# A change to a kernel

A Trainium2 kernel in Tile for eight cores. Each change is traced through the code before it is run; then its result is given, and at the end why.

## The inputs

From the reference program:

~~~python
kernel_name = 'mk_decoder_preln_d1_seqx_r4_38d478'
~~~

The reference program's inputs, by name, type and shape, before any split over the cores:

~~~text
x: bfloat16 [4, 512, 512]
ctx_1024: bfloat16 [4, 512, 256]
L0_attn_W_DKV_w: bfloat16 [128, 512]
L0_attn_W_DKV_b: bfloat16 [128]
L0_attn_W_UK_w: bfloat16 [2048, 128]
L0_attn_W_UK_b: bfloat16 [2048]
L0_attn_W_UV_w: bfloat16 [2048, 128]
L0_attn_W_UV_b: bfloat16 [2048]
L0_attn_W_KR_w: bfloat16 [64, 128]
L0_attn_W_KR_b: bfloat16 [64]
L0_attn_W_DQ_w: bfloat16 [384, 512]
L0_attn_W_DQ_b: bfloat16 [384]
L0_attn_W_UQ_w: bfloat16 [2048, 384]
L0_attn_W_UQ_b: bfloat16 [2048]
L0_attn_W_QR_w: bfloat16 [64, 128]
L0_attn_W_QR_b: bfloat16 [64]
L0_attn_W_O_w: bfloat16 [512, 2048]
L0_attn_W_O_b: bfloat16 [512]
L0_xattn_Wq: bfloat16 [128, 256]
L0_xattn_bq: bfloat16 [128]
L0_xattn_Wk: bfloat16 [128, 256]
L0_xattn_bk: bfloat16 [128]
L0_ffn_router_w: bfloat16 [8, 512]
L0_ffn_wg: bfloat16 [8, 512, 352]
L0_ffn_wu: bfloat16 [8, 512, 352]
L0_ffn_wd: bfloat16 [8, 352, 512]
L0_ffn_sg: bfloat16 [512, 704]
L0_ffn_su: bfloat16 [512, 704]
L0_ffn_sd: bfloat16 [704, 512]
~~~

## The kernel

This version passes the check below.

~~~python
import concourse.bass as bass
import concourse.tile as tile
from concourse import mybir
F32 = mybir.dt.float32
BF = mybir.dt.bfloat16
F16 = mybir.dt.float16
F32R = mybir.dt.float32r
ALU = mybir.AluOpType
ACT = mybir.ActivationFunctionType
AX = mybir.AxisListType
ALL8 = ("core_a", "core_b", "hbm")
BATCH = ("core_a", "core_b")
NH = 16
E, H = 8, 352
HS = 704
def input_shard_spec():
    return {
        "x": (BATCH, None, None),
        "ctx_1024": (BATCH, None, None),
        "L0_attn_W_UV_w": (ALL8, None),
        "L0_attn_W_UV_b": (ALL8,),
        "L0_attn_W_O_w": (None, ALL8),
    }
def kernel(tc, ins, outs):
    nc = tc.nc
    out = outs[0]
    I = {k.replace("L0_attn_", "").replace("L0_xattn_", "x").replace("L0_ffn_", "f"): v for k, v in ins.items()}
    from contextlib import ExitStack
    with ExitStack() as es:
        es.enter_context(nc.allow_non_contiguous_dma(reason="small bias columns"))
        sb = es.enter_context(tc.sbuf_pool(name="sb", bufs=1))
        wk = es.enter_context(tc.sbuf_pool(name="wk", bufs=2))
        ps = es.enter_context(tc.psum_pool(name="ps", bufs=2))
        off_pe = nc.tensor.snap((nc.tensor.partition_id() % 2) * 256)
        half_pl = nc.gpsimd.snap(nc.gpsimd.partition_id() % 2)
        wuq = sb.tile([128, NH, 384], BF, name="wuq", tag="wq")
        wuk = sb.tile([128, NH, 128], BF, name="wuk", tag="wuk")
        wuv = sb.tile([128, 2, 128], BF, name="wuv")
        wo = sb.tile([128, 4, 256], BF, name="wo")
        bq = sb.tile([128, NH], BF, name="bq")
        bv = sb.tile([128, 2], BF, name="bv")
        xraw = sb.tile([128, 4, 512], BF, name="xraw", tag="r4a")
        ctx = sb.tile([128, 4, 256], BF, name="ctx", tag="ctx")
        wdkv = sb.tile([128, 512], BF, name="wdkv")
        wdq = sb.tile([128, 3, 512], BF, name="wdq", tag="wdq")
        xbb = sb.tile([128, 2], BF, name="xbb")
        bo = sb.tile([128, 512], BF, name="bo")
        xwq = sb.tile([128, 256], BF, name="xwq")
        xwk = sb.tile([128, 256], BF, name="xwk")
        rw = sb.tile([8, 512], BF, name="rw")
        def pcol(v):
            return v[:].rearrange("(c p) -> p c", p=128)
        UQ = I["W_UQ_w"][:, :].rearrange("(h p) c -> p h c", p=128)
        UK = I["W_UK_w"][:, :].rearrange("(h p) c -> p h c", p=128)
        X = I["x"][0, :, :].rearrange("(t p) d -> p t d", p=128)
        bcol = sb.tile([128, 8], F32, name="bcol")
        nc.sync.dma_start(out=xraw[:, 0:2], in_=X[:, 0:2])
        nc.sync.dma_start(out=xraw[:, 2:4], in_=X[:, 2:4])
        nc.gpsimd.dma_start(out=bcol[:, 0:1], in_=pcol(I["W_DKV_b"]))
        nc.gpsimd.dma_start(out=bcol[:, 1:4], in_=pcol(I["W_DQ_b"]))
        nc.sync.dma_start(out=wdkv[:], in_=I["W_DKV_w"][:, :])
        nc.sync.dma_start(out=wdq[:], in_=I["W_DQ_w"][:, :].rearrange("(c p) d -> p c d", p=128))
        nc.sync.dma_start(out=wuk[:, 0:4], in_=UK[:, 0:4])
        nc.scalar.dma_start(out=bq[:], in_=pcol(I["W_UQ_b"]))
        nc.sync.dma_start(out=wuq[:, 0:4], in_=UQ[:, 0:4])
        nc.scalar.dma_start(out=bv[:], in_=pcol(I["W_UV_b"]))
        nc.sync.dma_start(out=wuk[:, 4:16], in_=UK[:, 4:16])
        nc.sync.dma_start(out=wo[:], in_=I["W_O_w"][:, :].rearrange("(c p) d -> p c d", p=128))
        nc.sync.dma_start(out=wuv[:], in_=I["W_UV_w"][:, :].rearrange("(h p) c -> p h c", p=128))
        nc.sync.dma_start(out=wuq[:, 4:8], in_=UQ[:, 4:8])
        nc.sync.dma_start(out=wuq[:, 8:12], in_=UQ[:, 8:12])
        nc.sync.dma_start(out=wuq[:, 12:16], in_=UQ[:, 12:16])
        nc.sync.dma_start(out=bo[:], in_=I["W_O_b"][:].partition_broadcast(128))
        nc.sync.dma_start(out=ctx[:], in_=I["ctx_1024"][0, :, :].rearrange("(t p) d -> p t d", p=128))
        nc.sync.dma_start(out=xwq[:], in_=I["xWq"][:, :])
        nc.sync.dma_start(out=xwk[:], in_=I["xWk"][:, :])
        nc.sync.dma_start(out=xbb[:, 0:1], in_=pcol(I["xbq"]))
        nc.sync.dma_start(out=xbb[:, 1:2], in_=pcol(I["xbk"]))
        nc.sync.dma_start(out=rw[:], in_=I["frouter_w"][:, :])
        sg = sb.tile([128, 4, HS], BF, name="sg")
        su = sb.tile([128, 4, HS], BF, name="su")
        sd = sb.tile([128, 6, 512], BF, name="sd")
        nc.sync.dma_start(out=sg[:], in_=I["fsg"][:, :].rearrange("(c p) h -> p c h", p=128))
        nc.sync.dma_start(out=su[:], in_=I["fsu"][:, :].rearrange("(c p) h -> p c h", p=128))
        nc.sync.dma_start(out=sd[:, 0:5, :], in_=I["fsd"][0:640, :].rearrange("(c p) d -> p c d", p=128))
        nc.sync.dma_start(out=sd[0:64, 5, :], in_=I["fsd"][640:704, :])
        EW = 2 * 4 * H + 3 * 512
        we = {}
        def load_expert(e, tag):
            w = sb.tile([128, EW], BF, name=f"we{e}", tag=tag)
            nc.sync.dma_start(out=w[:, 0:4 * H].rearrange("p (c h) -> p c h", c=4), in_=I["fwg"][e].rearrange("(c p) h -> p c h", p=128))
            nc.sync.dma_start(out=w[:, 4 * H:8 * H].rearrange("p (c h) -> p c h", c=4), in_=I["fwu"][e].rearrange("(c p) h -> p c h", p=128))
            nc.sync.dma_start(out=w[:, 8 * H:8 * H + 1024].rearrange("p (c d) -> p c d", c=2), in_=I["fwd"][e, 0:256, :].rearrange("(c p) d -> p c d", p=128))
            nc.sync.dma_start(out=w[0:96, 8 * H + 1024:], in_=I["fwd"][e, 256:352, :])
            we[e] = w
        for e in range(E - 1):
            load_expert(e, f"we{e}")
        idf = sb.tile([128, 128], F32, name="idf")
        nc.gpsimd.memset(idf[:], 0.0)
        nc.gpsimd.affine_select(out=idf[:], in_=idf[:], compare_op=ALU.not_equal, fill=1.0, base=0,
                                pattern=[[-1, 128]], channel_multiplier=1)
        idb = sb.tile([128, 128], BF, name="idb")
        idh = sb.tile([128, 128], F16, name="idh")
        ones = sb.tile([128, 128], F16, name="ones")
        nc.gpsimd.memset(ones[:], 1.0)
        nhalf = sb.tile([128, 4], F32, name="nhalf")
        nc.gpsimd.memset(nhalf[:], -0.5)
        def p_s():
            return ps.tile([128, 2, 512], F32, name="p_s", tag="s", bufs=2)
        def p_a():
            return ps.tile([128, 512], F32, name="p_a", tag="a", bufs=3)
        def p_ab():
            return ps.tile([128, 1024], BF, name="p_ab", tag="a", bufs=3)
        def p_t(dt):
            return ps.tile([128, 1024], dt, name="p_t", tag="t", bufs=1)
        mm = nc.tensor.matmul
        G8 = [list(range(8))]
        def ln_stats(srcs, name):
            nt = len(srcs)
            mv = sb.tile([128, nt, 2], F32, name=name + "_mv")
            ve = sb.tile([128, nt], F32, name=name + "_ve")
            rs = sb.tile([128, nt], F32, name=name + "_rs")
            for _ in ln_steps(srcs, mv, ve, rs):
                pass
            return mv, rs
        def ln_steps(srcs, mv, ve, rs):
            nt = len(srcs)
            for t, src in enumerate(srcs):
                st = wk.tile([128, 6], F32, name="bnst", bufs=4)
                nc.vector.bn_stats(out=st[:], in_=src)
                yield
                nc.vector.bn_aggr(out=mv[:, t, :], in_=st[:])
                yield
            nc.vector.tensor_scalar_add(ve[:], mv[:, :, 1], 1e-5)
            yield
            nc.gpsimd.tensor_tensor(out=rs[:], in0=ve[:], in1=nhalf[:, 0:nt], op=ALU.pow)
            yield
        def ln_begin(src, name):
            mv = sb.tile([128, 1, 2], F32, name=name + "_mv")
            ve = sb.tile([128, 1], F32, name=name + "_ve")
            rs = sb.tile([128, 1], F32, name=name + "_rs")
            return mv, rs, ln_steps([src], mv, ve, rs)
        ET = mybir.EngineType
        tiles = {}
        wdkvT = sb.tile([128, 4, 128], F32R, name="wdkvT", tag="wdkvT")
        wdqT = sb.tile([128, 4, 384], F32R, name="wdqT", tag="wdqT")
        xT = sb.tile([128, 4, 512], F32R, name="xT", tag="xT")
        cqT = sb.tile([128, 3, 256], F32R, name="cqT")
        ckvT = sb.tile([128, 512], F32R, name="ckvT")
        ckv = sb.tile([128, 4, 128], F16, name="ckv")
        qbs = sb.tile([128, NH], F32, name="qbs")
        scale = 1.0 / (128.0 ** 0.5)
        def st_wdkvT():
            pt = p_t(BF)
            for c in range(4):
                nc.tensor.transpose(pt[:, c * 128:(c + 1) * 128], wdkv[:, c * 128:(c + 1) * 128], idb[:])
            nc.scalar.copy(wdkvT[:].rearrange("p c k -> p (c k)"), pt[:, 0:512])
        def st_wdqT(g):
            pt = ps.tile([128, 2048], BF, name="p_w", tag="s", bufs=2)
            for k in range(2):
                for j in range(3):
                    c = g * 2 + k
                    nc.tensor.transpose(pt[:, (k * 3 + j) * 128:(k * 3 + j + 1) * 128], wdq[:, j, c * 128:(c + 1) * 128], idb[:])
            nc.scalar.copy(wdqT[:, g * 2:g * 2 + 2, :].rearrange("p c k -> p (c k)"), pt[:, 0:768])
        def st_xn(t, mv, rs, k):
            xn = sb.tile([128, 512], F32, name=f"l1_n{t}", tag=f"xn{t}")
            nc.vector.tensor_scalar(out=xn[:], in0=xraw[:, t, :], scalar1=mv[:, k, 0:1], scalar2=rs[:, k:k + 1],
                                    op0=ALU.subtract, op1=ALU.mult)
            return xn
        def st_xT(t, xn):
            p = p_a()
            for c in range(4):
                nc.tensor.transpose(p[:, c * 128:(c + 1) * 128], xn[:, c * 128:(c + 1) * 128], idf[:])
            dst, srcp = xT[:, :, t * 128:(t + 1) * 128], p[:].rearrange("p (c q) -> p c q", c=4)
            if t % 2 == 0:
                nc.vector.tensor_copy(dst, srcp)
            else:
                nc.scalar.copy(dst, srcp)
        def st_cq(j):
            p = p_a()
            for c in range(4):
                mm(p[:, 0:256], lhsT=wdqT[:, c, j * 128:(j + 1) * 128], rhs=xT[:, c, bass.ds(off_pe, 256)], start=(c == 0), stop=(c == 3))
            nc.scalar.activation(cqT[:, j, :], p[:, 0:256], ACT.Identity, bias=bcol[:, 1 + j:2 + j])
        def st_ckv():
            p = p_s()[:, 0, :]
            for c in range(4):
                mm(p, lhsT=wdkvT[:, c, :], rhs=xT[:, c, :], start=(c == 0), stop=(c == 3))
            nc.vector.tensor_scalar_add(ckvT[:], p, bcol[:, 0:1])
        def st_ckvn():
            p = p_a()
            for t in range(4):
                nc.tensor.transpose(p[:, t * 128:(t + 1) * 128], ckvT[:, t * 128:(t + 1) * 128].bitcast(F32), idf[:])
            nc.scalar.copy(ckv[:].rearrange("p t k -> p (t k)"), p[:])
        def st_qb(h0, h1):
            p = p_a()
            for h in range(h0, h1):
                mm(p[:, h:h + 1], lhsT=wuk[:, h, :], rhs=bq[:, h:h + 1], start=True, stop=True)
            nc.vector.tensor_scalar_mul(qbs[:, h0:h1], p[:, h0:h1], scale)
        def st_a(h):
            p = p_a()
            for c in range(3):
                mm(p[:, c * 128:(c + 1) * 128], lhsT=wuq[:, h, c * 128:(c + 1) * 128], rhs=wuk[:, h, :], start=True, stop=True)
            tiles["pA", h] = p
        def st_aev(h):
            p = tiles.pop(("pA", h))
            A = wk.tile([128, 384], F32R, name="A", bufs=4)
            if h % 2 == 0:
                nc.vector.tensor_copy(A[:], p[:, 0:384])
            else:
                nc.scalar.copy(A[:], p[:, 0:384])
            tiles["A", h] = A
        ctxT = sb.tile([128, 2, 512], BF, name="ctxT", tag="ctxT")
        xwT = sb.tile([128, 4, 128], BF, name="xwT")
        xqk = sb.tile([128, 2, 512], F32R, name="xqk")
        attT = sb.tile([128, 4, 512], F16, name="attT")
        def st_ctxT():
            nc.vector.tensor_copy(bcol[:, 4:6], xbb[:])
            pt = p_ab()
            for c in range(2):
                for t in range(4):
                    nc.tensor.transpose(pt[:, c * 512 + t * 128:c * 512 + (t + 1) * 128], ctx[:, t, c * 128:(c + 1) * 128], idb[:])
            nc.vector.tensor_copy(ctxT[:].rearrange("p c t -> p (c t)"), pt[:])
            pt = p_ab()
            for i, w in enumerate((xwq, xwk)):
                for c in range(2):
                    nc.tensor.transpose(pt[:, (i * 2 + c) * 128:(i * 2 + c + 1) * 128], w[:, c * 128:(c + 1) * 128], idb[:])
            nc.scalar.copy(xwT[:].rearrange("p c t -> p (c t)"), pt[:, 0:512])
        def st_xqk(i):
            p = p_a()
            for c in range(2):
                mm(p[:], lhsT=xwT[:, i * 2 + c, :], rhs=ctxT[:, c, :], start=(c == 0), stop=(c == 1))
            nc.scalar.activation(xqk[:, i, :], p[:], ACT.Identity, bias=bcol[:, 4 + i:5 + i])
        def st_xs(g):
            p = p_s()
            for k in range(2):
                m = g * 2 + k
                mm(p[:, k, :], lhsT=xqk[:, 0, m * 128:(m + 1) * 128], rhs=xqk[:, 1, :], start=True, stop=True)
            tiles["xs", g] = p
        def st_xt(g):
            P, _ = tiles.pop(("P", 100 + g))
            pt = p_t(F16)
            for n in range(4):
                for k in range(2):
                    nc.tensor.transpose(pt[:, n * 256 + k * 128:n * 256 + (k + 1) * 128], P[:, k, n * 128:(n + 1) * 128], idh[:])
            tiles["T", 100 + g] = pt
        def st_xev(g):
            pt = tiles.pop(("T", 100 + g))
            nc.vector.tensor_copy(attT[:, :, g * 256:(g + 1) * 256], pt[:].rearrange("p (n q) -> p n q", n=4))
        payB = sb.tile([128, 2 * 512 + 8], F16, name="payB")
        allB = sb.tile([128, 8, 2 * 512 + 8], F16, name="allB", tag="allB")
        woT = sb.tile([128, 2, 512], BF, name="woT", tag="ctx2")
        def st_woT():
            pt = p_t(BF)
            for h in range(2):
                for c in range(4):
                    nc.tensor.transpose(pt[:, h * 512 + c * 128:h * 512 + (c + 1) * 128], wo[:, c, h * 128:(h + 1) * 128], idb[:])
            nc.vector.tensor_copy(woT[:].rearrange("p h o -> p (h o)"), pt[:])
        def st_B(h):
            p = p_a()
            mm(p[:], lhsT=wuv[:, h, :], rhs=woT[:, h, :], start=True, stop=True)
            if h == 0:
                nc.scalar.copy(payB[:, h * 512:(h + 1) * 512], p[:])
            else:
                nc.vector.tensor_copy(payB[:, h * 512:(h + 1) * 512], p[:])
        def st_Bb():
            p = p_a()
            for c in range(4):
                for h in range(2):
                    mm(p[:, c:c + 1], lhsT=woT[:, h, c * 128:(c + 1) * 128], rhs=bv[:, h:h + 1], start=(h == 0), stop=(h == 1))
            nc.vector.tensor_copy(payB[:, 1024:1028], p[:, 0:4])
            nc.vector.tensor_tensor(out=payB[:, 1028:1032], in0=p[:, 0:4], in1=payB[:, 1024:1028], op=ALU.subtract)
        def st_Bsend():
            with tc.collective(replica_groups=G8, shared_outs=[allB[:]], sems=1) as cc:
                (sB,) = cc.sems
                cc.remote_dma_broadcast_einops(allB[:], payB[:], remote_sem=sB, repeat="R p f -> S p R f")
                cc.wait_inc(sB, 16, acquire=[allB[:]])
        obh = sb.tile([128, 2, 4], F16, name="obh")
        def st_obh():
            obs = sb.tile([128, 4], F32, name="obs")
            obp = sb.tile([128, 8, 4], F32, name="obp")
            nc.vector.tensor_tensor(out=obp[:], in0=allB[:, :, 1024:1028], in1=allB[:, :, 1028:1032], op=ALU.add)
            nc.vector.tensor_reduce(out=obs[:], in_=obp[:].rearrange("p r c -> p c r"), axis=AX.X, op=ALU.add)
            nc.vector.tensor_copy(obh[:, 0, :], obs[:])
            nc.vector.tensor_sub(obh[:, 1, :], obs[:], obh[:, 0, :])
        xbs = []
        def st_xb(t):
            xb = sb.tile([128, 512], F32, name=f"xb{t}", tag=f"xn{2 + t}")
            nc.gpsimd.tensor_tensor(out=xb[:], in0=xraw[:, bass.ds(half_pl * 2 + t, 1), :].rearrange("p a d -> p (a d)"), in1=bo[:], op=ALU.add)
            xbs.append(xb)
        UT = sb.tile([128, NH, 256], F16, name="UT", tag="xT")
        def st_q(h):
            p = p_a()
            A = tiles.pop(("A", h))
            for c in range(3):
                mm(p[:, 0:256], lhsT=A[:, c * 128:(c + 1) * 128], rhs=cqT[:, c, :], start=(c == 0), stop=(c == 2))
            qT = wk.tile([128, 256], F32R, name="qT", bufs=4)
            nc.scalar.activation(qT[:], p[:, 0:256], ACT.Identity, bias=qbs[:, h:h + 1], scale=scale)
            tiles["q", h] = qT
        def st_s(h):
            p = p_s()
            qT = tiles.pop(("q", h))
            for t in range(2):
                mm(p[:, t, :], lhsT=qT[:, t * 128:(t + 1) * 128], rhs=ckvT[:], start=True, stop=True)
            tiles["xs", h - 100] = p
        def st_soft(h):
            p = tiles.pop(("xs", h - 100))
            nmx = wk.tile([128, 2], F32, name="nmx", bufs=4)
            nc.vector.tensor_reduce(out=nmx[:], in_=p[:], axis=AX.X, op=ALU.max, negate=True)
            P = wk.tile([128, 2, 512], F16, name="P", bufs=5)
            den = wk.tile([128, 2], F32, name="den", bufs=4)
            for t in range(2):
                nc.scalar.activation(P[:, t, :], p[:, t, :], ACT.Exp, bias=nmx[:, t:t + 1], accum_out=den[:, t:t + 1])
            tiles["P", h] = (P, den)
        def st_norm(h):
            P, den = tiles["P", h]
            rden = wk.tile([128, 2], F32, name="rden", bufs=4)
            nc.vector.reciprocal(rden[:], den[:])
            for t in range(2):
                nc.gpsimd.tensor_scalar(out=P[:, t, :], in0=P[:, t, :], scalar1=rden[:, t:t + 1], scalar2=1.0, op0=ALU.mult, op1=ALU.mult)
        def st_t(h):
            P, _ = tiles.pop(("P", h))
            pt = p_t(F16)
            for n in range(4):
                for t in range(2):
                    nc.tensor.transpose(pt[:, n * 256 + t * 128:n * 256 + (t + 1) * 128], P[:, t, n * 128:(n + 1) * 128], idh[:])
            tiles["T", h] = pt
        def st_ev(h):
            PT = wk.tile([128, 4, 256], F16, name="PT", bufs=3)
            nc.vector.tensor_copy(PT[:].rearrange("p n q -> p (n q)"), tiles.pop(("T", h))[:])
            tiles["PT", h] = PT
        def st_u(h):
            PT = tiles.pop(("PT", h))
            p = p_a()
            for n in range(4):
                mm(p[:, 0:256], lhsT=ckv[:, n, :], rhs=PT[:, n, :], start=(n == 0), stop=(n == 3))
            tiles["U", h] = p
        def st_uev(h):
            nc.scalar.copy(UT[:, h, :], tiles.pop(("U", h))[:, 0:256])
        rwT = sb.tile([128, 4, 8], BF, name="rwT")
        def st_rwT():
            pt = p_ab()
            for c in range(4):
                nc.tensor.transpose(pt[:, c * 8:(c + 1) * 8], rw[:, c * 128:(c + 1) * 128], idb[0:8, 0:8])
            nc.scalar.copy(rwT[:].rearrange("p c e -> p (c e)"), pt[:, 0:32])
        x1 = sb.tile([128, 2, 512], F32, name="x1", tag="wdqT")
        x2 = sb.tile([128, 2, 512], F32, name="x2", tag="wuk")
        x1T = sb.tile([128, 4, 256], F16, name="x1T", tag="wdq")
        x2T = sb.tile([128, 4, 256], F16, name="x2T", tag="wdkvT")
        x2n = [None, None]
        pO = {}
        def st_o(t, h0, h1):
            if h0 == 0:
                pO[t] = p_s()
            for h in range(h0, h1):
                r, hl = h // 2, h % 2
                mm(pO[t][:, 0, :], lhsT=UT[:, h, t * 128:(t + 1) * 128], rhs=allB[:, r, hl * 512:(hl + 1) * 512], start=(h == 0), stop=False)
            if h1 == NH:
                for k in range(2):
                    for c in range(4):
                        mm(pO[t][:, 0, c * 128:(c + 1) * 128], lhsT=obh[:, k, c:c + 1].to_broadcast([128, 128]), rhs=idh[:], start=False, stop=(k == 1 and c == 3))
                nc.vector.tensor_tensor(out=x1[:, t, :], in0=pO[t][:, 0, :], in1=xbs[t][:], op=ALU.add)
        def ln_norm(src, t, tag, mv, rs):
            xn = sb.tile([128, 512], F16, name=f"{tag}_n{t}", tag=f"xn{t}")
            nc.vector.tensor_scalar(out=xn[:], in0=src, scalar1=mv[:, 0, 0:1], scalar2=rs[:, 0:1], op0=ALU.subtract, op1=ALU.mult)
            return xn
        def ln_T(xn, t, xnT):
            pt = p_t(F16)
            for c in range(4):
                nc.tensor.transpose(pt[:, c * 128:(c + 1) * 128], xn[:, c * 128:(c + 1) * 128], idh[:])
            nc.scalar.copy(xnT[:, :, t * 128:(t + 1) * 128], pt[:, 0:512].rearrange("p (c q) -> p c q", c=4))
        l2 = {}
        def ln2_end(t, mv, rs):
            mrs = sb.tile([128, 1], F32, name=f"l2_mrs{t}")
            nc.vector.scalar_tensor_tensor(out=mrs[:], in0=mv[:, :, 0], scalar=-1.0, in1=rs[:], op0=ALU.mult, op1=ALU.mult)
            x1c = sb.tile([128, 512], F32, name=f"x1c{t}", tag=f"xn{2 + t}")
            nc.scalar.activation(x1c[:], x1[:, t, :], ACT.Identity, bias=mrs[:])
            l2[t] = (rs, x1c)
        def st_x1T(t):
            p = p_a()
            for c in range(4):
                nc.tensor.transpose(p[:, c * 128:(c + 1) * 128], x1[:, t, c * 128:(c + 1) * 128], idf[:])
            nc.scalar.copy(x1T[:, :, t * 128:(t + 1) * 128], p[:].rearrange("p (c q) -> p c q", c=4))
        def st_apply(t):
            rs, x1c = l2[t]
            p = p_a()
            for n in range(4):
                mm(p[:], lhsT=x1T[:, n, t * 128:(t + 1) * 128], rhs=attT[:, n, :], start=(n == 0), stop=(n == 3))
            nc.vector.scalar_tensor_tensor(out=x2[:, t, :], in0=p[:], scalar=rs[:, 0:1], in1=x1c[:], op0=ALU.mult, op1=ALU.add)
        CAP = 128
        SCH = [(o, min(128, HS - o)) for o in range(0, HS, 128)]
        KCH = [(0, 128), (128, 128), (256, 96)]
        iota1 = sb.tile([128, CAP], F16, name="iota1")
        upper = sb.tile([128, 128], F16, name="upper")
        gate = sb.tile([128, 2, E], F32, name="gate")
        posm = sb.tile([128, 2, E], F32, name="posm")
        msk = sb.tile([128, 2, E], F16, name="msk")
        res = sb.tile([128, 2, 2, 256], BF, name="res", tag="r4a")
        F = {}
        def st_consts():
            ii = sb.tile([128, CAP], mybir.dt.int32, name="ii")
            nc.gpsimd.iota(ii[:], pattern=[[1, CAP]], base=1, channel_multiplier=0)
            nc.gpsimd.tensor_copy(iota1[:], ii[:])
            nc.gpsimd.memset(upper[:], 1.0)
            nc.gpsimd.affine_select(out=upper[:], in_=upper[:], compare_op=ALU.is_gt, fill=0.0, base=0,
                                    pattern=[[1, 128]], channel_multiplier=-1)
        def st_router():
            p = p_a()
            lg = p[:, 0:2 * E].rearrange("p (t e) -> p t e", t=2)
            for t in range(2):
                for c in range(4):
                    mm(lg[:, t, :], lhsT=x2T[:, c, t * 128:(t + 1) * 128], rhs=rwT[:, c, :], start=(c == 0), stop=(c == 3))
            nm = sb.tile([128, 2], F32, name="nm")
            nc.vector.tensor_reduce(out=nm[:], in_=lg, axis=AX.X, op=ALU.max, negate=True)
            ex = sb.tile([128, 2, E], F32, name="ex")
            sm = sb.tile([128, 2], F32, name="sm")
            for t in range(2):
                nc.scalar.activation(ex[:, t, :], lg[:, t, :], ACT.Exp, bias=nm[:, t:t + 1], accum_out=sm[:, t:t + 1])
            rsm = sb.tile([128, 2], F32, name="rsm")
            nc.vector.reciprocal(rsm[:], sm[:])
            gs = sb.tile([128, 2, E], F32, name="gs")
            top = sb.tile([128, 2, 8], F32, name="top")
            for t in range(2):
                nc.vector.tensor_scalar_mul(gs[:, t, :], ex[:, t, :], rsm[:, t:t + 1])
                nc.vector.max(out=top[:, t, :], in_=gs[:, t, :])
            for t in range(2):
                nc.vector.tensor_scalar(out=msk[:, t, :], in0=gs[:, t, :], scalar1=top[:, t, 1:2], scalar2=1.0, op0=ALU.is_ge, op1=ALU.mult)
            F["gs"] = gs
        def st_gate():
            gs = F["gs"]
            mk = sb.tile([128, 2, E], F32, name="mk")
            dm = sb.tile([128, 2], F32, name="dm")
            nc.vector.tensor_tensor(out=mk[:], in0=gs[:], in1=msk[:], op=ALU.mult)
            nc.vector.tensor_reduce(out=dm[:], in_=mk[:], axis=AX.X, op=ALU.add)
            nc.vector.tensor_scalar_add(dm[:], dm[:], 1e-20)
            rdm = sb.tile([128, 2], F32, name="rdm")
            nc.vector.reciprocal(rdm[:], dm[:])
            for t in range(2):
                nc.vector.tensor_scalar_mul(gate[:, t, :], mk[:, t, :], rdm[:, t:t + 1])
        def st_pos():
            p = p_a()
            ps3 = p[:, 0:3 * E].rearrange("p (t e) -> p t e", t=3)
            mm(ps3[:, 0, :], lhsT=upper[:], rhs=msk[:, 0, :], start=True, stop=True)
            mm(ps3[:, 1, :], lhsT=upper[:], rhs=msk[:, 1, :], start=True, stop=False)
            mm(ps3[:, 1, :], lhsT=ones[:], rhs=msk[:, 0, :], start=False, stop=True)
            for t in range(2):
                mm(ps3[:, 2, :], lhsT=ones[:], rhs=msk[:, t, :], start=(t == 0), stop=(t == 1))
            cmx = sb.tile([128, 1], F32, name="cmx")
            cmi = sb.tile([128, 1], mybir.dt.int32, name="cmi")
            F["cmi"] = cmi
            nc.vector.scalar_tensor_tensor(out=posm[:], in0=ps3[:, 0:2, :], scalar=1.0, in1=msk[:], op0=ALU.add, op1=ALU.mult)
            nc.vector.tensor_reduce(out=cmx[:], in_=ps3[:, 2, :], axis=AX.X, op=ALU.max)
            nc.vector.tensor_copy(cmi[:], cmx[:])
        def st_count():
            F["cnt"] = nc.values_load(F["cmi"][0:1, 0:1], engines=[ET.PE, ET.DVE, ET.Activation, ET.Pool], min_val=0, max_val=256)
        def st_overflow(e0, e1):
            with tc.If(F["cnt"] > CAP, preferred_fallthrough_block=True):
                late = wk.tile([128, 2, E], F32, name="late", bufs=1)
                nc.vector.scalar_tensor_tensor(out=late[:], in0=posm[:], scalar=float(CAP), in1=gate[:], op0=ALU.is_gt, op1=ALU.mult)
                for e in range(e0, e1):
                    w = we[e]
                    acts = []
                    for j, (o, n) in enumerate(KCH):
                        p = p_a()
                        for i in range(2):
                            for c in range(4):
                                b = i * 4 * H + c * H + o
                                mm(p[0:n, i * 256:(i + 1) * 256], lhsT=w[:, b:b + n], rhs=x2T[:, c, :], start=(c == 0), stop=(c == 3))
                        ac = wk.tile([128, 256], BF, name="ac", tag="sl", bufs=3)
                        nc.scalar.activation(ac[0:n, :], p[0:n, 0:256], ACT.Silu)
                        nc.vector.tensor_tensor(out=ac[0:n, :], in0=p[0:n, 256:512], in1=ac[0:n, :], op=ALU.mult)
                        acts.append(ac)
                    p = p_s()
                    for t in range(2):
                        for j, (o, n) in enumerate(KCH):
                            mm(p[:, t, :], lhsT=acts[j][0:n, t * 128:(t + 1) * 128], rhs=w[0:n, 8 * H + j * 512:8 * H + (j + 1) * 512], start=(j == 0), stop=(j == 2))
                        nc.vector.scalar_tensor_tensor(out=x2[:, t, :], in0=p[:, t, :], scalar=late[:, t, e:e + 1], in1=x2[:, t, :], op0=ALU.mult, op1=ALU.add)
        def st_S(e0, e1):
            for t in range(2):
                if e0 == 0:
                    F["S", t] = wk.tile([128, E, CAP], F16, name="S", tag="P", bufs=5)
            for e in range(e0, e1):
                for t in range(2):
                    nc.vector.tensor_scalar(out=F["S", t][:, e, :], in0=iota1[:], scalar1=posm[:, t, e:e + 1], scalar2=1.0, op0=ALU.is_equal, op1=ALU.mult)
        def st_G():
            for t in range(2):
                F["G", t] = wk.tile([128, E, CAP], F16, name="G", tag="P", bufs=5)
            for e in range(E):
                for t in range(2):
                    nc.gpsimd.tensor_scalar(out=F["G", t][:, e, :], in0=iota1[:], scalar1=posm[:, t, e:e + 1], scalar2=gate[:, t, e:e + 1], op0=ALU.is_equal, op1=ALU.mult)
        def st_GT(g):
            pt = p_t(F16)
            for k in range(4):
                for t in range(2):
                    nc.tensor.transpose(pt[:, k * 256 + t * 128:k * 256 + (t + 1) * 128], F["G", t][:, g * 4 + k, :], idh[:])
            GT = wk.tile([128, 4, 256], F16, name="GT", tag="PT", bufs=3)
            nc.vector.tensor_copy(GT[:].rearrange("p e q -> p (e q)"), pt[:])
            F["GT", g] = GT
        def st_shared_up(j):
            o, n = SCH[j]
            if j == 0:
                F["sa"] = wk.tile([128, len(SCH), 256], BF, name="sact", bufs=1)
            p = p_a()
            for i, w in enumerate((sg, su)):
                for c in range(4):
                    mm(p[0:n, i * 256:(i + 1) * 256], lhsT=w[:, c, o:o + n], rhs=x2T[:, c, :], start=(c == 0), stop=(c == 3))
            sl = wk.tile([128, 384], BF, name="sl", bufs=3)
            nc.scalar.activation(sl[0:n, 0:256], p[0:n, 0:256], ACT.Silu)
            nc.vector.tensor_tensor(out=F["sa"][0:n, j, :], in0=p[0:n, 256:512], in1=sl[0:n, 0:256], op=ALU.mult)
        def st_shared_down(hc):
            for t in range(2):
                if hc == 1 or t == 0:
                    p = p_a()
                F["acc", hc, t] = p[:, t * 256:(t + 1) * 256] if hc == 0 else p[:, 0:256]
                for j, (o, n) in enumerate(SCH):
                    mm(F["acc", hc, t], lhsT=F["sa"][0:n, j, t * 128:(t + 1) * 128], rhs=sd[0:n, j, hc * 256:(hc + 1) * 256],
                       start=(j == 0 and (t == 0 or hc == 1)), stop=False)
        def st_gather(e):
            p = p_a()
            for c in range(4):
                for t in range(2):
                    mm(p[:, c * 128:(c + 1) * 128], lhsT=x2n[t][:, c * 128:(c + 1) * 128], rhs=F["S", t][:, e, :], start=(t == 0), stop=(t == 1))
            xe = wk.tile([128, 4, CAP], F16, name="xe", tag="A", bufs=4)
            nc.vector.tensor_copy(xe[:].rearrange("p c s -> p (c s)"), p[:])
            F["xe", e] = xe
        def st_up(e):
            w, xe = we[e], F["xe", e]
            p = p_s()
            for i in range(2):
                for j in range(3):
                    for c in range(4):
                        o = i * 4 * H + c * H + j * 128
                        mm(p[:, i, j * 128:(j + 1) * 128], lhsT=w[:, o:o + 128], rhs=xe[:, c, :], start=(c == 0), stop=(c == 3))
            sl = wk.tile([128, 384], BF, name="sl", bufs=3)
            nc.scalar.activation(sl[:], p[:, 0, 0:384], ACT.Silu)
            nc.vector.tensor_tensor(out=F["act"][:, e, :], in0=p[:, 1, 0:384], in1=sl[:], op=ALU.mult)
        def st_down(hc, e, k):
            w = we[e]
            p = p_s() if k % 3 < 2 else ps.tile([128, 1, 512], F32, name="p_y", tag="t", bufs=1)
            for j, (o, n) in enumerate(KCH):
                d0 = 8 * H + j * 512 + hc * 256
                mm(p[:, 0, 0:256], lhsT=F["act"][0:n, e, j * 128:(j + 1) * 128], rhs=w[0:n, d0:d0 + 256], start=(j == 0), stop=(j == 2))
            y = F["y"][:, hc, e, :]
            if e % 2 == 0:
                nc.scalar.copy(y, p[:, 0, 0:256])
            else:
                nc.vector.tensor_copy(y, p[:, 0, 0:256])
        def st_scatter(hc, e, t):
            mm(F["acc", hc, t], lhsT=F["GT", e // 4][:, e % 4, t * 128:(t + 1) * 128], rhs=F["y"][:, hc, e, :], start=False,
               stop=(e == E - 1 and (t == 1 or hc == 1)))
        def st_res(hc, t):
            nc.vector.tensor_tensor(out=res[:, hc, t, :], in0=F["acc", hc, t], in1=x2[:, t, hc * 256:(hc + 1) * 256], op=ALU.add)
        def ffn():
            st_router()
            st_shared_up(0)
            st_shared_up(1)
            st_pos()
            st_S(0, 2)
            st_shared_up(2)
            st_gate()
            st_G()
            st_shared_up(3)
            F["act"] = sb.tile([128, E, 384], BF, name="eact", tag="wdqT")
            F["y"] = sb.tile([128, 2, E, 256], BF, name="ey", tag="xT")
            st_gather(0)
            st_shared_up(4)
            st_gather(1)
            st_S(2, 4)
            st_shared_up(5)
            for e in range(E):
                st_up(e)
                if e + 2 < E:
                    st_gather(e + 2)
                if e in (0, 2):
                    st_S(e + 4, e + 6)
                if e == 4:
                    st_GT(0)
                if e == 5:
                    st_GT(1)
                if e == 3:
                    st_count()
                if e == 4:
                    st_overflow(0, 4)
            st_overflow(4, 8)
            st_shared_down(0)
            for e in range(E):
                st_down(0, e, e)
                if e >= 1:
                    for t in range(2):
                        st_scatter(0, e - 1, t)
            for t in range(2):
                st_scatter(0, E - 1, t)
            for t in range(2):
                st_res(0, t)
            st_shared_down(1)
            for e in range(E):
                st_down(1, e, e)
            for t in range(2):
                for e in range(E):
                    st_scatter(1, e, t)
                st_res(1, t)
        def output():
            every = sb.tile([128, 8 * 1024], BF, name="every", tag="allB")
            ov = out[:, :, :].rearrange("b (h t p) d -> p (b h) t d", h=2, t=2)
            pieces = [(0, 512, res[:, 0].rearrange("p t d -> p (t d)")), (4096, 256, res[:, 1, 0]), (6144, 256, res[:, 1, 1])]
            evs = [every[:, off:off + 8 * n].rearrange("p (r f) -> p r f", r=8) for off, n, _ in pieces]
            with tc.collective(replica_groups=G8, shared_outs=evs, sems=3) as cc:
                sems = cc.sems
                for k, (_, _, src) in enumerate(pieces):
                    cc.remote_dma_broadcast_einops(evs[k], src, remote_sem=sems[k], repeat="R p f -> S p R f")
                for k in range(3):
                    cc.wait_inc(sems[k], 16, acquire=[evs[k]])
            for t in range(2):
                nc.sync.dma_start(out=ov[:, :, t, 0:256], in_=evs[0][:, :, t * 256:(t + 1) * 256])
            for t in range(2):
                nc.sync.dma_start(out=ov[:, :, t, 256:512], in_=evs[1 + t])
        with tc.manual_schedule(engines={ET.PE, ET.DVE, ET.Activation, ET.Pool}):
            def warm(n):
                pw = p_a()
                for i in range(n):
                    mm(pw[:, 0:128], lhsT=ones[:], rhs=ones[:], start=True, stop=True)
            warm(34)
            nc.vector.tensor_copy(idb[:], idf[:])
            nc.vector.tensor_copy(idh[:], idf[:])
            st01 = ln_stats([xraw[:, t, :] for t in (0, 1)], "l10")
            st23 = ln_stats([xraw[:, t, :] for t in (2, 3)], "l11")
            st_wdkvT()
            st_wdqT(0)
            st_wdqT(1)
            xn = {}
            for g, (mv, rs) in enumerate((st01, st23)):
                for k in range(2):
                    xn[2 * g + k] = st_xn(2 * g + k, mv, rs, k)
            for t in range(4):
                st_xT(t, xn[t])
            st_qb(0, 4)
            st_a(0)
            st_aev(0)
            for j in range(3):
                st_cq(j)
            st_ckv()
            st_q(0)
            for h in (1, 2):
                st_a(h)
                st_aev(h)
            st_q(1)
            items = list(range(8)) + [100, 101] + list(range(8, NH))
            n_it = len(items)
            def at(j):
                return items[j] if 0 <= j < n_it else None
            for i in range(n_it + 4):
                it, i1, i3, i4 = at(i), at(i - 1), at(i - 3), at(i - 4)
                own = it is not None and it < 100
                if own:
                    st_s(it)
                elif it is not None:
                    st_xs(it - 100)
                if own and it + 2 < NH:
                    st_q(it + 2)
                if i4 is not None:
                    if i4 < 100:
                        st_ev(i4)
                        st_u(i4)
                        st_uev(i4)
                    else:
                        st_xev(i4 - 100)
                if own and it + 3 < NH:
                    st_a(it + 3)
                    if (it + 3) % 2 == 1:
                        st_aev(it + 3)
                if i3 is not None:
                    if i3 < 100:
                        st_t(i3)
                    else:
                        st_xt(i3 - 100)
                if it is not None:
                    st_soft(it)
                if i == 2:
                    st_Bsend()
                if i1 is not None:
                    st_norm(i1)
                if own and it + 3 < NH and (it + 3) % 2 == 0:
                    st_aev(it + 3)
                if i == 0:
                    st_qb(4, 16)
                    st_ckvn()
                if i == 1:
                    st_woT()
                    st_B(0)
                    st_B(1)
                    st_Bb()
                if i == 5:
                    st_ctxT()
                    st_rwT()
                if i == 6:
                    st_xqk(0)
                if i == 7:
                    st_xqk(1)
                if i == 13:
                    st_consts()
                if i == 14:
                    st_xb(0)
                if i == 15:
                    st_xb(1)
                if i == 17:
                    st_obh()
                if i == 18:
                    st_o(0, 0, 6)
                if i == 19:
                    st_o(0, 6, 12)
                if i == 20:
                    st_o(1, 0, 6)
                if i == 21:
                    st_o(0, 12, 15)
            st_o(0, 15, 16)
            mv, rs, st = ln_begin(x1[:, 0, :], "l2_0")
            for _ in st:
                pass
            st_o(1, 6, 11)
            st_x1T(0)
            ln2_end(0, mv, rs)
            st_o(1, 11, 16)
            mv2, rs2, st2 = ln_begin(x1[:, 1, :], "l2_1")
            next(st2)
            st_apply(0)
            mv3, rs3, st3 = ln_begin(x2[:, 0, :], "l3_0")
            next(st2)
            next(st2)
            next(st3)
            next(st2)
            next(st3)
            st_x1T(1)
            next(st3)
            ln2_end(1, mv2, rs2)
            next(st3)
            warm(22)
            st_apply(1)
            warm(22)
            x2n[0] = ln_norm(x2[:, 0, :], 0, "l3", mv3, rs3)
            mv4, rs4, st4 = ln_begin(x2[:, 1, :], "l3_1")
            for _ in st4:
                pass
            ln_T(x2n[0], 0, x2T)
            warm(18)
            x2n[1] = ln_norm(x2[:, 1, :], 1, "l3", mv4, rs4)
            ln_T(x2n[1], 1, x2T)
            load_expert(E - 1, "wq")
            ffn()
        output()
~~~

## The check

Each version is built for the chip and then run in the instruction-level simulator with its race detector on. The run must end, and the outputs must be finite and agree with the reference within bounds. A version can fail by a data race, a semaphore race, a deadlock, NaN or inf, wrong values, a read of memory that it has not written, or a refusal by the build. The simulator fills memory that was never written with NaN and refuses most reads of bytes that still belong to an earlier tile. Tile gives a tile its slot at its first write; tiles of one tag take their slots in the order in which the code first writes them, while other ready work may be reordered; a deadlock over slots is found when the kernel is built.

## Change 1, to the kernel above

~~~diff
--- before.py
+++ after.py
@@ -576,10 +576,8 @@
                     st_GT(0)
                 if e == 5:
                     st_GT(1)
-                if e == 3:
-                    st_count()
-                if e == 4:
-                    st_overflow(0, 4)
+            st_count()
+            st_overflow(0, 4)
             st_overflow(4, 8)
             st_shared_down(0)
             for e in range(E):
~~~

### Trace

1. The diff has one hunk, in `ffn()`. It removes `if e == 3: st_count()` and `if e == 4: st_overflow(0, 4)` from the expert loop and places `st_count()` and `st_overflow(0, 4)` after the loop, directly before `st_overflow(4, 8)`. Touched: `F["cmi"]`, `F["cnt"]`, `x2`, the tags "late" (bufs=1), "sl" (bufs=3), "a" (3 PSUM slots), "s" (2 PSUM slots). No shape or index changes.

2. Does `F["cnt"]` exist before its first use? `st_pos` writes `F["cmi"]` and runs before the loop. `st_count` now follows e=7 and sets `F["cnt"]`; both overflow calls come after it. The load reads `cmi[0:1, 0:1]`, written by `nc.vector.tensor_copy(cmi[:], cmx[:])`. The tile `cmi` is in `sb` with its own name, so nothing replaces it in between. This closes.

3. Are the values used inside the If still live? `late` reads `posm` and `gate`, both own-named `sb` tiles, written in `st_pos` and `st_gate`. `x2T` has tag "wdkvT" and nothing later in that tag. `we[0..7]` are not replaced: `we7` takes tag "wq" after `wuq`, the last of that tag. So experts 0 to 3 read the same weights later as before.

4. PSUM slots. Bytes: tag "s" is 2 slots of 4 KiB (2 banks each), "a" 3 banks, "t" 1 bank: 4+3+1 = 8 banks. Could a tile be held open across the moved If? At the loop's end `st_gather` tiles (tag "a") are evacuated to `xe`, `st_up` tiles (tag "s") to `F["act"]`, and `st_GT` tiles (tag "t") to `GT`. `st_shared_down(0)`, which holds one "a" tile through the scatters, comes after `st_overflow(4, 8)`. So at the moved If no long-lived PSUM tile is open. In the old position e=4 the state was the same kind: `st_gather(6)` and `st_up(4)` had been written with their evacuations.

5. Tag "sl" in SBUF: three slots, used by `st_shared_up`, `st_up` and `ac`. Inside the overflow each expert holds three `ac` tiles until the down matmuls, and releases them before the next expert. In the new place the earlier `sl` tiles of `st_up(5..7)` are read by `F["act"]` multiplications issued before the If. A circular wait needs an earlier reader behind the If; none is found. The first trip e=0, a middle trip e=2 and the last e=3 each take 3 `ac` tiles in rotation.

6. Tag "late", bufs=1: first `late` is read by experts 0 to 3 on the vector engine, the second is written in the second If after those reads. In the old code the same two tiles came in the same order. With the two Ifs adjacent, the slot is released by instructions in the first If, ahead of the second. No wait runs backwards.

7. Does anything between e=4 and the loop's end depend on the update of `x2`? `st_overflow` does `x2 += late * p`. Readers of `x2` after `ffn` begins are only `st_res`, which runs after both Ifs. `st_gather` reads `x2n`, and `st_shared_up` reads `x2T`, neither of them changed by the overflow. Order of the additions over e stays 0 to 7, so the sums are the same whether or not the branch is taken.

8. Engines of the register: `values_load(..., engines=[ET.PE, ET.DVE, ET.Activation, ET.Pool])`. Under `tc.manual_schedule` those four engines keep code order. Does the load now sit directly before its branch, and is that a hazard? The load is a read of SBUF tracked on `cmi`, written long before; the branch uses the register on the same engine, so the adjacency costs latency only. The old code had `st_up(4)`, `st_gather(6)`, `st_S(8, 10)`-like work in between, which needs a check: `if e in (0, 2): st_S(e + 4, e + 6)` gives st_S(4,6) and st_S(6,8), so e=4 calls none. This corrects the wording: between load and branch stood `st_gather(5)`, `st_up(4)`, `st_gather(6)` and `st_GT(0)`, none of which touches the register.

9. `st_GT(0)` and `st_GT(1)` remain at e=4 and e=5, ahead of the Ifs now. They write the "PT" tag (3 slots, two GT tiles) and read `F["G"]`; the overflow touches neither. Tag "P" with 5 slots holds S and G, four tiles, untouched by the If.

10. Weighing: the riskiest new access is the overflow's taking of "sl" and "s" slots right after `st_up(7)`. It is closed by the evacuations written inside `st_up` before the If. The later `x2` update is closed by `st_res` being its only reader. The move appears to cost only time, so the forecast is a pass.

Verdict before the run: it passes the check (chance of passing: 93 in 100).

### Result

The version passed the check.

## Why change 1 passed

A near version deadlocked:

~~~text
concourse.bass_interp.DeadlockException: Deadlock detected!
Tile p_a_2091 (needed by I-2088, BassTileConditionalBlock from kernel.py::456) is waiting for a slot of tag 'a' of pool 'ps' (bufs=3); only 1 of that tag's slots is held (by p_a_2075), but this control-flow block can't start until as many are free as its body uses.
If the tiles on a line above must be live at the same time, raise bufs= for their tag or give some of them another tag.
Core 0, ins I-2272, InstMatmult from kernel.py::541 deadlocked waiting for instruction I-2263, InstMatmult from kernel.py::475 to start in instruction I-2272
[cut]
~~~

From that version to this one:

~~~diff
--- before.py
+++ after.py
@@ -577,9 +577,8 @@
                 if e == 5:
                     st_GT(1)
-                if e == 3:
-                    st_count()
+            st_count()
             st_overflow(0, 4)
+            st_overflow(4, 8)
             st_shared_down(0)
-            st_overflow(4, 8)
             for e in range(E):
                 st_down(0, e, e)
~~~

The place where this could most easily have broken is the pool of "a" PSUM slots at the two conditional blocks. `st_overflow` calls `p_a()` for every `KCH` chunk, and the near version's message states the rule: "this control-flow block can't start until as many are free as its body uses". Tag "a" has `bufs=3`.

`st_shared_down(0)` takes one "a" tile. With `hc == 0` both `F["acc", 0, t]` are halves of that tile, and it stays open until the `st_scatter` calls finish the sums and `st_res(0, t)` reads them.

In this version both `st_overflow(0, 4)` and `st_overflow(4, 8)` stand before `st_shared_down(0)`, so no accumulator is held when either block starts. The earlier "a" tiles, those of `st_gather`, are released by the copy to `xe`.

The near version placed `st_overflow(4, 8)` after `st_shared_down(0)`. Its run reports one slot of tag 'a' held, by p_a_2075, and the block waiting for p_a_2091. Likely p_a_2075 is the shared accumulator: the message does not name the function. Its release needs scatters and a read that, under `manual_schedule`, come after the block on the same engines, so the wait closes on itself. The rule comes from the message; the order comes from the code.

On a chip. No chip run of this version is shown, and a pass in the simulator leaves that open.

The trace in hindsight. The forecast was right. Step 4 decided it: it notes that `st_shared_down(0)`, holding one "a" tile through the scatters, comes after `st_overflow(4, 8)`. It did not state what the message says of tag 'a' at this block, that it "can't start until as many are free as its body uses"; the message supplies that.

Step 3 is loosely worded: "the last of that tag" stands next to `wuq`, while `we7` is the last of tag "wq"; its conclusion, that no expert's weights are replaced, holds.

Steps 7 and 10 call `st_res` the only reader of `x2` once `ffn` begins. That is false, since `st_overflow` itself reads `x2` as `in1`; the result stands because both blocks keep their order and come before `st_res`.

Step 8's "`st_S(8, 10)`-like work" is corrected there to no call. Its corrected list is still wrong by one entry: in the trip e=3 `st_gather(5)` is called before `st_count()`, so between load and branch stood only `st_up(4)`, `st_gather(6)` and `st_GT(0)`. The conclusion is not affected, since none of them touches the register.

Step 10 names "sl" and "s" as the riskiest slots; the near run shows the fault in tag 'a'. The pass settles the doubts about the "sl" and "late" slots for the build.

To carry over. When a conditional block is moved in a manually scheduled Tile kernel, list, for each tag of which its body writes new tiles, the tiles that are still open at the new place, and check that all the slots the body needs for its new tiles are free or are released ahead of the block.
